# Last batch's value projection, gated residual and output stores split into smaller pieces across PE, ACT, DVE, Pool and SP

A Trainium2 kernel in raw Bass, reviewed for correctness before it was run.

## The reference

~~~python
import numpy as np
import jax
import jax.numpy as jnp
def _softmax(x, axis=-1):
    return jax.nn.softmax(x, axis=axis)
def _gelu(x):
    return jax.nn.gelu(x, approximate=True)
def _silu(x):
    return jax.nn.silu(x)
def _sigmoid(x):
    return jax.nn.sigmoid(x)
def _layernorm(x, axis=-1, eps=1e-05):
    m = jnp.mean(x, axis=axis, keepdims=True)
    v = jnp.var(x, axis=axis, keepdims=True)
    return (x - m) / jnp.sqrt(v + eps)
def _scatter_add(tgt, idx, src, axis=0):
    return tgt.at[idx].add(src)
def _segment_sum(src, seg, n):
    return jax.ops.segment_sum(src, seg, n)
kernel_name = 'mk_adaln_d1_jaxref_r4_645181'
def setup_inputs(seed: int=0):
    np.random.seed(seed)
    _w = jnp.asarray
    def _L0_attn_setup():
        import jax, jax.numpy as jnp
        import numpy as np
        DT_MAX = 10.0
        RATE_EPS = 0.0001
        def _ssm_forward(x, W_in, W_state, W_dt, b_dt, A_log, W_C, D, W_out):
            B, L, d_model = x.shape
            ug = jnp.einsum('bld,ed->ble', x, W_in)
            u, gate = jnp.split(ug, 2, axis=-1)
            b_t = jnp.einsum('bld,nd->bln', u, W_state)
            dt_t = jnp.minimum(jax.nn.softplus(jnp.einsum('bld,nd->bln', u, W_dt) + b_dt), DT_MAX)
            rate = jax.nn.softplus(A_log) + RATE_EPS
            decay = jnp.clip(jnp.exp(-dt_t * rate), 0.0, 1.0)
            def step(h, inp):
                d_t, bt = inp
                h = d_t * h + (1.0 - d_t) * bt
                return (h, h)
            h0 = jnp.zeros((B, b_t.shape[-1]), x.dtype)
            xs = (jnp.swapaxes(decay, 0, 1), jnp.swapaxes(b_t, 0, 1))
            _, hs = jax.lax.scan(step, h0, xs)
            hs = jnp.swapaxes(hs, 0, 1)
            y = jnp.einsum('bln,dn->bld', hs, W_C)
            z = y * jax.nn.silu(gate) + x * D
            return jnp.einsum('bld,ed->ble', z, W_out)
        key = jax.random.key(seed)
        ks = jax.random.split(key, 8)
        B, L, D_MODEL, D_STATE = (4, 512, 256, 128)
        s = lambda fan_in: 1.0 / np.sqrt(fan_in)
        return {'x': jax.random.normal(ks[0], (B, L, D_MODEL), jnp.float32), 'W_in': jax.random.normal(ks[1], (2 * D_MODEL, D_MODEL), jnp.float32) * s(D_MODEL), 'W_state': jax.random.normal(ks[2], (D_STATE, D_MODEL), jnp.float32) * s(D_MODEL), 'W_dt': jax.random.normal(ks[3], (D_STATE, D_MODEL), jnp.float32) * s(D_MODEL), 'b_dt': jax.random.normal(ks[4], (D_STATE,), jnp.float32) * s(D_MODEL), 'A_log': jnp.zeros((D_STATE,), jnp.float32), 'W_C': jax.random.normal(ks[5], (D_MODEL, D_STATE), jnp.float32) * s(D_STATE), 'D': jnp.ones((D_MODEL,), jnp.float32), 'W_out': jax.random.normal(ks[6], (D_MODEL, D_MODEL), jnp.float32) * s(D_MODEL)}
    _L0_attn_in = _L0_attn_setup()
    def _L0_ffn_setup():
        import jax, jax.numpy as jnp
        import numpy as np
        DIM = 256
        def _reference_tuple_inner(x, W_r, W_k, W_v, mu_r, mu_k):
            B, T, C = x.shape
            x_prev = jnp.concatenate([jnp.zeros((B, 1, C), x.dtype), x[:, :-1, :]], axis=1)
            xr = mu_r * x + (1.0 - mu_r) * x_prev
            xk = mu_k * x + (1.0 - mu_k) * x_prev
            r = jax.nn.sigmoid(jnp.einsum('btc,dc->btd', xr, W_r))
            k = jnp.einsum('btc,dc->btd', xk, W_k)
            k_act = jnp.square(jax.nn.relu(k))
            out = r * jnp.einsum('btc,dc->btd', k_act, W_v)
            new_state = x[:, -1, :]
            return (out, new_state)
        key = jax.random.key(seed)
        ks = jax.random.split(key, 6)
        B, T, C = (8, 512, DIM)
        x = jax.random.normal(ks[0], (B, T, C), dtype=jnp.float32)
        s = 1.0 / np.sqrt(C)
        W_r = jax.random.uniform(ks[1], (C, C), jnp.float32, -s, s)
        W_k = jax.random.uniform(ks[2], (C, C), jnp.float32, -s, s)
        W_v = jax.random.uniform(ks[3], (C, C), jnp.float32, -s, s)
        mu_r = jax.random.uniform(ks[4], (C,), jnp.float32)
        mu_k = jax.random.uniform(ks[5], (C,), jnp.float32)
        return {'x': x, 'W_r': W_r, 'W_k': W_k, 'W_v': W_v, 'mu_r': mu_r, 'mu_k': mu_k}
    _L0_ffn_in = _L0_ffn_setup()
    _L0_c = _w((lambda *s: np.random.randn(*s).astype(np.float32) * 0.05)(16, 256))
    _L0_wmod = _w((lambda *s: np.random.randn(*s).astype(np.float32) * 0.05)(256, 6 * 256) * 256 ** (-0.5))
    _d = {'L0_attn_x': _L0_attn_in['x'], 'L0_attn_W_in': _L0_attn_in['W_in'], 'L0_attn_W_state': _L0_attn_in['W_state'], 'L0_attn_W_dt': _L0_attn_in['W_dt'], 'L0_attn_b_dt': _L0_attn_in['b_dt'], 'L0_attn_A_log': _L0_attn_in['A_log'], 'L0_attn_W_C': _L0_attn_in['W_C'], 'L0_attn_D': _L0_attn_in['D'], 'L0_attn_W_out': _L0_attn_in['W_out'], 'L0_ffn_W_r': _L0_ffn_in['W_r'], 'L0_ffn_W_k': _L0_ffn_in['W_k'], 'L0_ffn_W_v': _L0_ffn_in['W_v'], 'L0_ffn_mu_r': _L0_ffn_in['mu_r'], 'L0_ffn_mu_k': _L0_ffn_in['mu_k'], 'L0_c': _L0_c, 'L0_wmod': _L0_wmod}
    _x0 = _d['L0_attn_x']
    _d['L0_attn_x'] = jax.random.normal(jax.random.fold_in(jax.random.key(seed), 1), (16, 512, 256), dtype=_x0.dtype)
    del _x0
    return _d
def reference(L0_attn_x, L0_attn_W_in, L0_attn_W_state, L0_attn_W_dt, L0_attn_b_dt, L0_attn_A_log, L0_attn_W_C, L0_attn_D, L0_attn_W_out, L0_ffn_W_r, L0_ffn_W_k, L0_ffn_W_v, L0_ffn_mu_r, L0_ffn_mu_k, L0_c, L0_wmod):
    def _L0_attn_ref(x, W_in, W_state, W_dt, b_dt, A_log, W_C, D, W_out):
        import jax, jax.numpy as jnp
        import numpy as np
        DT_MAX = 10.0
        RATE_EPS = 0.0001
        def _ssm_forward(x, W_in, W_state, W_dt, b_dt, A_log, W_C, D, W_out):
            B, L, d_model = x.shape
            ug = jnp.einsum('bld,ed->ble', x, W_in)
            u, gate = jnp.split(ug, 2, axis=-1)
            b_t = jnp.einsum('bld,nd->bln', u, W_state)
            dt_t = jnp.minimum(jax.nn.softplus(jnp.einsum('bld,nd->bln', u, W_dt) + b_dt), DT_MAX)
            rate = jax.nn.softplus(A_log) + RATE_EPS
            decay = jnp.clip(jnp.exp(-dt_t * rate), 0.0, 1.0)
            def step(h, inp):
                d_t, bt = inp
                h = d_t * h + (1.0 - d_t) * bt
                return (h, h)
            h0 = jnp.zeros((B, b_t.shape[-1]), x.dtype)
            xs = (jnp.swapaxes(decay, 0, 1), jnp.swapaxes(b_t, 0, 1))
            _, hs = jax.lax.scan(step, h0, xs)
            hs = jnp.swapaxes(hs, 0, 1)
            y = jnp.einsum('bln,dn->bld', hs, W_C)
            z = y * jax.nn.silu(gate) + x * D
            return jnp.einsum('bld,ed->ble', z, W_out)
        return _ssm_forward(x, W_in, W_state, W_dt, b_dt, A_log, W_C, D, W_out)
    def _L0_ffn_ref(x, W_r, W_k, W_v, mu_r, mu_k):
        import jax, jax.numpy as jnp
        import numpy as np
        DIM = 256
        def _reference_tuple_inner(x, W_r, W_k, W_v, mu_r, mu_k):
            B, T, C = x.shape
            x_prev = jnp.concatenate([jnp.zeros((B, 1, C), x.dtype), x[:, :-1, :]], axis=1)
            xr = mu_r * x + (1.0 - mu_r) * x_prev
            xk = mu_k * x + (1.0 - mu_k) * x_prev
            r = jax.nn.sigmoid(jnp.einsum('btc,dc->btd', xr, W_r))
            k = jnp.einsum('btc,dc->btd', xk, W_k)
            k_act = jnp.square(jax.nn.relu(k))
            out = r * jnp.einsum('btc,dc->btd', k_act, W_v)
            new_state = x[:, -1, :]
            return (out, new_state)
        return _reference_tuple_inner(x, W_r, W_k, W_v, mu_r, mu_k)[0]
    x = L0_attn_x
    mod = (_silu(L0_c) @ L0_wmod).reshape(L0_c.shape[0], 6, 1, -1)
    sa, ca, ga, sb, cb, gb = (mod[:, 0], mod[:, 1], mod[:, 2], mod[:, 3], mod[:, 4], mod[:, 5])
    ga = (2 * (ga >= 0) - 1) * jnp.maximum(jnp.abs(ga), 0.25)
    gb = (2 * (gb >= 0) - 1) * jnp.maximum(jnp.abs(gb), 0.25)
    h = _layernorm(x, axis=-1) * (1 + ca) + sa
    x = x + ga * _L0_attn_ref(h, L0_attn_W_in, L0_attn_W_state, L0_attn_W_dt, L0_attn_b_dt, L0_attn_A_log, L0_attn_W_C, L0_attn_D, L0_attn_W_out)
    h = _layernorm(x, axis=-1) * (1 + cb) + sb
    x = x + gb * _L0_ffn_ref(h, L0_ffn_W_r, L0_ffn_W_k, L0_ffn_W_v, L0_ffn_mu_r, L0_ffn_mu_k)
    return x
_drawn_inputs = setup_inputs
def setup_inputs(seed=0):
    import zlib
    import numpy as np
    out = dict(_drawn_inputs(seed))
    spreads = {'L0_attn_A_log': (0.0, 0.8), 'L0_attn_D': (1.0, 0.2)}
    factors = {'L0_attn_b_dt': 8.0,
     'L0_ffn_W_r': 8.0,
     'L0_ffn_W_k': 3.13,
     'L0_ffn_W_v': 2.869,
     'L0_ffn_mu_r': 8.0,
     'L0_ffn_mu_k': 5.186}
    for name, (base, spread) in spreads.items():
        noise = np.random.default_rng([zlib.crc32(name.encode()), seed]).standard_normal(out[name].shape)
        drawn = base * np.exp(spread * noise) if base else spread * noise
        out[name] = jnp.asarray(drawn.astype(out[name].dtype))
    for name, factor in factors.items():
        out[name] = (out[name] * factor).astype(out[name].dtype)
    return out
~~~

## The kernel before

This version passed the check below.

Parts that the change does not touch are left out, as marked.

~~~python
from contextlib import ExitStack
import numpy as np
import concourse.bass as bass
from concourse import mybir
F32 = mybir.dt.float32
F32R = mybir.dt.float32r
BF16 = mybir.dt.bfloat16
ALU = mybir.AluOpType
ACT = mybir.ActivationFunctionType
P = 128
EPS = 1e-5
RATE_EPS = 1e-4
DT_MAX = 10.0
GATE_MIN = 0.25
def before(eng, sem, count):
    if count > 0:
        eng.wait_ge(sem, count)
def adaln_block(nc, x_tok_d, x_ch_d, w_d, wmod_d, c_d, cols_d, ident_d, out_d):
    NB, T, C = x_tok_d.shape
    CH = C // P
    TT = T // P
    NS = P
    EXP_MAX = float(np.expm1(DT_MAX))
    with ExitStack() as ctx:
        def sb(name, shape, dt=F32):
            return ctx.enter_context(nc.sbuf_tensor(name, shape, dt))
        def sem(name):
            return ctx.enter_context(nc.semaphore(name))
# ... lines 29 to 34 left out
        IN_U, DT_STATE, GATE = 0, C, C + 2 * NS
        MIX_K, MIX_R, MIX_V, OUT = 0, C, 2 * C, 3 * C
# ... lines 37 to 59 left out
        KEY, REC = 0, 1
# ... lines 61 to 67 left out
        shift1 = sb("shift1", [P, 2, TT])
        xn1 = sb("xn1", [P, TT, C])
        stats2 = sb("stats2", [P, 2, TT, 6])
        mv2 = sb("mv2", [P, 2, 5, TT])
        rstd2 = sb("rstd2", [P, 2, TT])
        xn2 = sb("xn2", [P, TT, C])
        shift2 = sb("shift2", [P, TT])
        neg_mean2 = sb("neg_mean2", [P, TT])
        h = sb("h", [P, 2, CH, T])
        h_hi = sb("h_hi", [P, CH, T], F32R)
        h_lo = sb("h_lo", [P, CH, T], F32R)
        dt = sb("dt", [P, T])
        decay = sb("decay", [P, T])
        state = sb("state", [P, T])
        state_hi = sb("state_hi", [P, T], F32R)
        state_lo = sb("state_lo", [P, T], F32R)
        silu = sb("silu", [P, CH, T])
        z = sb("z", [P, CH, T])
        z_hi = sb("z_hi", [P, CH, T], F32R)
        z_lo = sb("z_lo", [P, CH, T], F32R)
        prev = sb("prev", [P, 2, CH, T + 1])
        xk = sb("xk", [P, CH, T])
        xk_hi = sb("xk_hi", [P, CH, T], F32R)
        xk_lo = sb("xk_lo", [P, CH, T], F32R)
        xr = sb("xr", [P, CH, T])
        xr_hi = sb("xr_hi", [P, CH, T], F32R)
        xr_lo = sb("xr_lo", [P, CH, T], F32R)
        k_act = sb("k_act", [P, CH, T])
        k_hi = sb("k_hi", [P, CH, T], F32R)
        k_lo = sb("k_lo", [P, CH, T], F32R)
        r_gate = sb("r_gate", [P, CH, T])
        x2 = wmod[:].rearrange("p a b -> p (a b)")[:, 0:2 * CH * T].rearrange("p (q c t) -> p q c t", q=2, c=CH)
        WHOLE, LAST = 2, NB - 1
        slot = [ctx.enter_context(nc.psum_tensor(f"slot{i}", [P, CH, T], F32)) for i in range(4)]
        ps_front, ps_y = slot[0], slot[0]
        ps_o, ps_r = slot[1], slot[1]
        ps_n = slot[2]
        def ps_h(k):
            return slot[1] if 0 < k <= WHOLE else slot[0]
        def ps_gate(k):
            return slot[3] if k <= WHOLE else slot[2]
        def ps_x1(k):
            return (slot[2] if k == 0 else slot[3] if k < LAST else slot[0])[:].rearrange("p a b -> p (a b)").rearrange("p (t c) -> p t c", t=TT)
        def ps_v(k):
            return slot[3] if k < LAST else slot[2]
        def ps_k(k):
            return slot[2] if k < LAST else slot[0]
        s_w, s_wgate, s_wl, s_wy = sem("w_in"), sem("w_gate_in"), sem("w_late_in"), sem("w_y_in")
        s_wmod, s_wmod2, s_cols, s_c, s_id = sem("wmod_first_in"), sem("wmod_rest_in"), sem("cols_in"), sem("c_in"), sem("ident_in")
        s_xt = sems("x_tok_in", 3)
        s_xc = sems("x_ch_in", 2)
        s_out = sems("x2_out", 2)
        zeros_ok, consts_ok, csilu_ok, front_ps, front_ok = sem("zeros_ok"), sem("consts_ok"), sem("csilu_ok"), sem("front_ps"), sem("front_ok")
        mod1_ps, mod1_ok, mod_ps, mod_ok, mod_step = sem("mod1_ps"), sem("mod1_ok"), sem("mod_ps"), sem("mod_ok"), sem("mod_step")
        rate_step, rate_exp, rate_ln, rate_ok = sem("rate_step"), sem("rate_exp"), sem("rate_ln"), sem("rate_ok")
        wsplit_hi, wsplit_lo = sem("wsplit_hi"), sem("wsplit_lo")
        wl_hi_ok, wl_lo_ok, wy_hi_ok, wy_lo_ok = sem("wl_hi_ok"), sem("wl_lo_ok"), sem("wy_hi_ok"), sem("wy_lo_ok")
        mix_step, mix_ok = sem("mix_step"), sem("mix_ok")
        t1_ps, dt_ps, b_ps, g_ps, y_ps, o_ps = sem("t1_ps"), sem("dt_ps"), sem("b_ps"), sem("g_ps"), sem("y_ps"), sem("o_ps")
        t2_ps, t3_half_ps, t3_ps, k_half_ps, k_ps, r_ps, v_half_ps, v_ps = sem("t2_ps"), sem("t3_half_ps"), sem("t3_ps"), sem("k_half_ps"), sem("k_ps"), sem("r_ps"), sem("v_half_ps"), sem("v_ps")
        xn1a_ok, h0_ok, h_ok, hhi_ok, e_ok, l_ok, decay_ok = sem("xn1a_ok"), sem("h0_ok"), sem("h_ok"), sem("hhi_ok"), sem("e_ok"), sem("l_ok"), sem("decay_ok")
        shi_ok, silu_ok, tanh_ok, khi_ok, relu_ok, kact_ok = sem("shi_ok"), sem("silu_ok"), sem("tanh_ok"), sem("khi_ok"), sem("relu_ok"), sem("kact_ok")
        zhi_ok, prev_ok, xkhi_ok, xrhi_ok = sems("zhi_ok"), sems("prev_ok"), sems("xkhi_ok"), sems("xrhi_ok")
        st1_ok, mv1_ok, xn1b_ok = sem("st1_ok"), sem("mv1_ok"), sem("xn1b_ok")
        st2_ok, halves2_ok, spread2_ok, mv2_ok = sem("st2_ok"), sem("halves2_ok"), sem("spread2_ok"), sem("mv2_ok")
        xn2a_ok, xn2b_ok = sem("xn2a_ok"), sem("xn2b_ok")
        shift2_ok, half_k_ok = sem("shift2_ok"), sems("half_k_ok")
        half_relu_ok = sems("half_relu_ok")
        khi_half_ok = sems("khi_half_ok")
        clip_ok, drive_ok, state_ok, yg_ok, rv_ok = sem("clip_ok"), sem("drive_ok"), sem("state_ok"), sem("yg_ok"), sem("rv_ok")
        z_ok, x1_ok, xk_ok, xr_ok, x2_ok = sems("z_ok"), sems("x1_ok"), sems("xk_ok"), sems("xr_ok"), sems("x2_ok")
        spread1_ok, slo_ok, rstd1_ok, shift1_ok, rstd2_ok, first_ok = sem("spread1_ok"), sem("slo_ok"), sem("rstd1_ok"), sem("shift1_ok"), sem("rstd2_ok"), sem("first_ok")
        hlo_ok, zlo_ok, xklo_ok, xrlo_ok, klo_ok = sems("hlo_ok"), sems("zlo_ok"), sems("xklo_ok"), sems("xrlo_ok"), sems("klo_ok")
        def col(j):
            return cols[:, j:j + 1]
        def mod_at(j, k):
            return mod[:, j, k:k + 1]
        def live(k):
            return 0 <= k < NB
        STEPS = range(3, NB + 4)
        def split(k):
# ... lines 149 to 151 left out
        def _(sp):
            def load_tokens(k):
                sp.dma_start(x_tok[:, k % 3], x_tok_d[k].rearrange("(t p) c -> p t c", p=P)).then_inc(s_xt[k % 3], 16)
            def load_channels(k):
                sp.dma_start(x_ch[:, k % 2], x_ch_d[k].rearrange("(c p) t -> p c t", p=P)).then_inc(s_xc[k % 2], 16)
            load_tokens(0)
            w_early_d = w_d[:, 0:CH * 3 * C].rearrange("p (c n) -> p c n", c=CH)
            sp.dma_start(w_early[:, :, 0:GATE], w_early_d[:, :, 0:GATE]).then_inc(s_w, 16)
            wmod_cols = wmod_d.rearrange("(c p) n -> p c n", p=P)
            sp.dma_start(wmod[:, :, 0:2 * C], wmod_cols[:, :, 0:2 * C]).then_inc(s_wmod, 16)
            sp.dma_start(w_early[:, :, GATE:], w_early_d[:, :, GATE:]).then_inc(s_wgate, 16)
            load_tokens(1)
            sp.dma_start(w_y, w_d[:, CH * 7 * C:]).then_inc(s_wy, 16)
            sp.dma_start(wmod[:, :, 2 * C:], wmod_cols[:, :, 2 * C:]).then_inc(s_wmod2, 16)
            load_tokens(2)
            sp.dma_start(w_in[:, CH * 3 * C:CH * 7 * C], w_d[:, CH * 3 * C:CH * 7 * C]).then_inc(s_wl, 16)
            load_channels(0)
            load_channels(1)
            for s in range(0, NB + 4):
                a, b, d = s, s - 1, s - 3
                if live(a + 3) and live(a):
                    sp.wait_ge(xn1a_ok, a + 1)
                    sp.wait_ge(xn1b_ok, a + 1)
                    load_tokens(a + 3)
                if live(d):
                    if d < NB - 1:
                        sp.wait_ge(x2_ok[1], d + 1)
                        sp.wait_ge(x2_ok[0], d + 1)
                        sp.dma_start(out_d[d].rearrange("(c p) t -> p c t", p=P), x2[:, d % 2]).then_inc(s_out[d % 2], 16)
                    else:
                        for c in (0, 1):
                            sp.wait_ge(x2_ok[c], d + 1)
                            sp.dma_start(out_d[d, c * P:(c + 1) * P], x2[:, d % 2, c]).then_inc(s_out[d % 2], 16)
                if live(b) and live(b + 2):
                    sp.wait_ge(x1_ok[0], b + 1)
                    sp.wait_ge(x1_ok[1], b + 1)
                    load_channels(b + 2)
            sp.wait_ge(s_out[0], 16 * (NB // 2))
            sp.wait_ge(s_out[1], 16 * (NB // 2 + 1))
        @block.tensor
        def _(pe):
            def half(outs, w, at, x, c, first=False, last=False):
                for d, out in enumerate(outs):
                    ins = nc.tensor.matmul(out, w[:, c, at + d * P:at + (d + 1) * P], x[:, c, :], start=first, stop=last)
                return ins
            def to_channels(out, x, tiles=range(TT)):
                for c in range(CH):
                    for t in tiles:
                        last = nc.tensor.transpose(out[:, c, t * P:(t + 1) * P], x[:, t, c * P:(c + 1) * P], ident[:])
                return last
            def modulation(first, n, out):
                for j in range(n):
                    for c in range(CH):
                        last = nc.tensor.matmul(out[:, j * NB:(j + 1) * NB], wmod[:, c, (first + j) * P:(first + j + 1) * P],
                                                c_silu[:, c * NB:(c + 1) * NB], start=(c == 0), stop=(c == CH - 1))
                return last
            def keep_warm(out, n):
# ... lines 209 to 305 left out
            first_norm(1)
            modulation(7, 5, slot[2][:, 1, 3 * NB:]).then_inc(mod_ps, 1)
            pe.wait_ge(s_wl, 16)
            attention_out(0, 0)
# ... lines 310 to 333 left out
            for s in STEPS:
                a, b, c, d = s, s - 1, s - 2, s - 3
                if d == LAST:
# ... lines 337 to 339 left out
                    for j in range(CH):
                        for i in range(CH):
                            pe.wait_ge(xk_ok[i], d + 1)
                            last = half([k_out[j]], w_late, MIX_K + j * P, xk, i, first=(i == 0), last=(i == CH - 1))
                        last.then_inc(k_half_ps if j == 0 else k_ps, 1)
                    pe.wait_ge(klo_ok[0], d)
                    half(v_out(d - 1), wl_hi, MIX_V, k_lo, 0)
                    pe.wait_ge(klo_ok[1], d)
                    half(v_out(d - 1), wl_hi, MIX_V, k_lo, 1, last=True).then_inc(v_ps, 1)
                elif live(d):
                    if d == 0:
# ... lines 351 to 366 left out
                if split(c):
                    pe.wait_ge(zlo_ok[1], c - WHOLE + 1)
                    half(o_out, wl_hi, OUT, z_lo, 1, last=True).then_inc(o_ps, 1)
                if live(b) and b > WHOLE:
                    pe.wait_ge(hhi_ok, b)
# ... lines 372 to 381 left out
                if live(d) and d < LAST:
                    pe.wait_ge(xklo_ok[1], d + 1)
                    half(k_out, wl_hi, MIX_K, xk_lo, 1, last=True).then_inc(k_ps, 1)
                if live(b) and b > WHOLE:
                    pe.wait_ge(hlo_ok[0], b)
# ... lines 387 to 391 left out
                if live(d):
                    pe.wait_ge(xrhi_ok[0], d + 1)
                    if not live(c):
                        pe.wait_ge(tanh_ok, d)
                    half(r_out, wl_hi, MIX_R, xr_hi, 0, first=True)
                    half(r_out, wl_lo, MIX_R, xr_hi, 0)
# ... lines 398 to 427 left out
                if live(c) and c < LAST:
                    pe.wait_ge(xn2a_ok, c + 1)
                    if live(b):
                        pe.wait_ge(silu_ok, b + 1)
                        if b == WHOLE:
                            pe.wait_ge(relu_ok, d + 1)
                    else:
                        pe.wait_ge(relu_ok, d + 1)
                    to_channels(ps_n, xn2, range(0, TT // 2))
                if live(d):
                    pe.wait_ge(xrlo_ok[1], d + 1)
                    half(r_out, wl_hi, MIX_R, xr_lo, 1, last=True).then_inc(r_ps, 1)
                if live(c) and c < LAST:
                    pe.wait_ge(xn2b_ok, c + 1)
                    to_channels(ps_n, xn2, range(TT // 2, TT)).then_inc(t3_ps, 1)
                if d == LAST:
                    for done in xr_ok:
                        pe.wait_ge(done, d + 1)
                    for j in range(CH):
                        for i in range(CH):
                            pe.wait_ge(khi_half_ok[i], 1)
                            half([v_out(d)[j]], wl_hi, MIX_V + j * P, k_hi, i, first=(i == 0))
                            half([v_out(d)[j]], wl_lo, MIX_V + j * P, k_hi, i)
                        for i in range(CH):
                            pe.wait_ge(klo_ok[i], d + 1)
                            last = half([v_out(d)[j]], wl_hi, MIX_V + j * P, k_lo, i, last=(i == CH - 1))
                        last.then_inc(v_half_ps if j == 0 else v_ps, 1)
                elif live(d):
                    pe.wait_ge(khi_ok, d + 1)
                    if c == LAST:
                        pe.wait_ge(x2_ok[0], d)
                        pe.wait_ge(x2_ok[1], d)
                    for i in range(CH):
                        half(v_out(d), wl_hi, MIX_V, k_hi, i, first=(i == 0))
                        half(v_out(d), wl_lo, MIX_V, k_hi, i)
                        if c == LAST and i == 0:
                            pe.wait_ge(relu_ok, d + 1)
                            pe.wait_ge(xn2a_ok, c + 1)
                            pe.wait_ge(xn2b_ok, c + 1)
                            for j in range(CH):
                                for t in range(TT):
                                    last = nc.tensor.transpose(ps_n[:, j, t * P:(t + 1) * P], xn2[:, t, j * P:(j + 1) * P], ident[:])
                                last.then_inc(t3_half_ps if j == 0 else t3_ps, 1)
                if live(a):
                    first_norm(a)
# ... lines 473 to 486 left out
                if live(d) and d < LAST - 1:
                    pe.wait_ge(klo_ok[1], d + 1)
                    half(v_out(d), wl_hi, MIX_V, k_lo, 1, last=True).then_inc(v_ps, 1)
                if split(b):
                    pe.wait_ge(zhi_ok[1], b - WHOLE + 1)
# ... lines 492 to 497 left out
        def _(act):
# ... lines 499 to 504 left out
            act.wait_ge(rate_step, 2)
            nc.scalar.activation(rate[:, 1:2], rate[:, 0:1], ACT.Exp, scale=-1.0).then_inc(rate_exp, 1)
            act.wait_ge(rate_exp, 1)
            nc.scalar.activation(rate[:, 2:3], rate[:, 1:2], ACT.Ln, bias=1.0).then_inc(rate_ln, 1)
            def gate(k):
                act.wait_ge(r_ps, k + 1)
                before(act, rv_ok, k)
                nc.scalar.activation(r_gate[:], ps_r[:], ACT.Tanh, scale=0.5).then_inc(tanh_ok, 1)
            def ln1_apply(k):
                act.wait_ge(shift1_ok, k + 1)
# ... lines 515 to 528 left out
            def exponential(k):
                act.wait_ge(dt_ps, k + 1)
                nc.scalar.activation(dt[:], ps_front[:, 0, :], ACT.Exp, bias=col(B_DT)).then_inc(e_ok, 1)
            def decays(k):
                act.wait_ge(clip_ok, k + 1)
                nc.scalar.activation(dt[:], dt[:], ACT.Ln, bias=1.0).then_inc(l_ok, 1)
                act.wait_ge(l_ok, k + 1)
                before(act, state_ok, k)
                if k == 0:
                    act.wait_ge(rate_ok, 1)
                nc.scalar.activation(decay[:], dt[:], ACT.Exp, scale=rate[:, 0:1]).then_inc(decay_ok, 1)
            def rounded_xk(k, i):
                act.wait_ge(xk_ok[i], k + 1)
# ... lines 542 to 559 left out
            for at in (MIX_K, MIX_R):
                nc.scalar.copy(wl_hi[:, :, at:at + C], w_late[:, :, at:at + C]).then_inc(wl_hi_ok, 1)
            act.wait_ge(t1_ps, 2)
            modulated(1, 0)
# ... lines 564 to 570 left out
            for at in (MIX_V, OUT):
                nc.scalar.copy(wl_hi[:, :, at:at + C], w_late[:, :, at:at + C]).then_inc(wl_hi_ok, 1)
            act.wait_ge(s_wy, 16)
            nc.scalar.copy(wy_hi[:], w_y).then_inc(wy_hi_ok, 1)
# ... lines 575 to 593 left out
            for s in STEPS:
# ... lines 595 to 637 left out
                if live(d):
# ... lines 639 to 644 left out
                    if d < LAST:
                        nc.scalar.activation(k_hi[:], k_act[:], ACT.Square).then_inc(khi_ok, 1)
                    else:
                        for i in range(CH):
                            act.wait_ge(k_half_ps if i == 0 else k_ps, 1 if i == 0 else d + 1)
                            nc.scalar.activation(k_act[:, i], ps_k(d)[:, i], ACT.Relu).then_inc(half_relu_ok[i], 1)
                            act.wait_ge(half_relu_ok[i], 1)
                            nc.scalar.activation(k_hi[:, i], k_act[:, i], ACT.Square).then_inc(khi_half_ok[i], 1)
                            nc.scalar.activation(k_act[:, i], k_act[:, i], ACT.Square).then_inc(half_k_ok[i], 1)
                if live(b):
                    if b > WHOLE:
                        gate_silu(b)
                if c == LAST:
                    act.wait_ge(shift2_ok, 1)
                    act.wait_ge(t3_ps, c)
                    for t in range(TT // 2, TT):
                        last = nc.scalar.activation(xn2[:, t, :], ps_x1(c)[:, t, :], ACT.Identity, bias=shift2[:, t:t + 1], scale=rstd2[:, c % 2, t:t + 1])
                    last.then_inc(xn2b_ok, 1)
                if live(d) and d < LAST:
                    nc.scalar.activation(k_act[:], k_act[:], ACT.Square).then_inc(kact_ok, 1)
                if live(d) and c < LAST or d == LAST:
                    gate(d)
                if live(c) and c < LAST:
                    act.wait_ge(t3_ps, c + 1)
                    before(act, xk_ok[0], c)
                    previous(KEY, 0, c)
                    before(act, xr_ok[0], c)
                    previous(REC, 0, c).then_inc(prev_ok[0], 1)
                if split(b):
                    act.wait_ge(z_ok[0], b + 1)
                    before(act, o_ps, b)
                    nc.scalar.copy(z_hi[:, 0], z[:, 0]).then_inc(zhi_ok[0], 1)
                if live(c) and c < LAST:
                    before(act, xr_ok[1], c)
                    previous(REC, 1, c)
                    before(act, xk_ok[1], c)
                    previous(KEY, 1, c).then_inc(prev_ok[1], 1)
                if c == LAST:
                    act.wait_ge(t3_half_ps, 1)
                    act.wait_ge(xk_ok[0], c)
                    previous(KEY, 0, c).then_inc(prev_ok[0], 1)
# ... lines 686 to 696 left out
        def _(dve):
# ... lines 698 to 705 left out
            def mean_variance(st, mv, st_ok, halves_ok, spread_ok, mv_ok, k):
                dve.wait_ge(st_ok, k + 1)
                nc.vector.tensor_tensor(mv[:, 2, :], st[:, :, 1], st[:, :, 4], ALU.subtract)
                nc.vector.scalar_tensor_tensor(mv[:, 3, :], st[:, :, 2], EPS * C, st[:, :, 5], ALU.add, ALU.add).then_inc(halves_ok, 1)
                dve.wait_ge(halves_ok, k + 1)
                nc.vector.scalar_tensor_tensor(mv[:, 0, :], mv[:, 2, :], -0.5, st[:, :, 1], ALU.mult, ALU.add)
                if k == LAST:
                    nc.vector.scalar_tensor_tensor(neg_mean2[:], mv[:, 2, :], 0.5, st[:, :, 1], ALU.mult, ALU.subtract)
                nc.vector.scalar_tensor_tensor(mv[:, 4, :], mv[:, 2, :], 0.25, mv[:, 2, :], ALU.mult, ALU.mult).then_inc(spread_ok, 1)
                dve.wait_ge(spread_ok, k + 1)
                nc.vector.scalar_tensor_tensor(mv[:, 1, :], mv[:, 3, :], 1.0 / C, mv[:, 4, :], ALU.mult, ALU.add).then_inc(mv_ok, 1)
            def ln1_stats(k):
                dve.wait_ge(s_xt[k % 3], 16 * (k // 3 + 1))
# ... lines 719 to 735 left out
            def rest_of_modulation():
# ... lines 737 to 743 left out
                nc.vector.scalar_tensor_tensor(mod[:, GATE1:GATE1 + CH, :], gate_sgn[:, 0:CH], -1.0, gate_abs[:, 0:CH], ALU.add, ALU.mult)
                nc.vector.scalar_tensor_tensor(mod[:, GATE2:GATE2 + CH, :], gate_sgn[:, 6:6 + CH], -1.0, gate_abs[:, 6:6 + CH], ALU.add, ALU.mult).then_inc(mod_ok, 1)
                for mix, mu in ((KEY, MU_K), (REC, MU_R)):
                    for i in range(CH):
# ... lines 748 to 751 left out
                last.then_inc(mix_ok, 1)
            def residual(k, i):
                nc.vector.scalar_tensor_tensor(x2[:, k % 2, i], ps_v(k)[:, i], mod_at(GATE2 + i, k), x1[:, k % 3, i, :], ALU.mult, ALU.add).then_inc(x2_ok[i], 1)
            def after_attention(k):
                dve.wait_ge(o_ps, k + 1)
                dve.wait_ge(s_xc[k % 2], 16 * (k // 2 + 1))
                for i in (1, 0):
                    before(dve, x2_ok[i], k - 2)
                    nc.vector.scalar_tensor_tensor(x1[:, k % 3, i, :], ps_o[:, i, :], mod_at(GATE1 + i, k), x_ch[:, k % 2, i, :], ALU.mult, ALU.add).then_inc(x1_ok[i], 1)
            def mixed(x, mix, i, k, done):
                nc.vector.scalar_tensor_tensor(x[:, i, :], ps_n[:, i, :], mix_now[:, mix, i, k:k + 1], prev[:, mix, i, 0:T], ALU.mult, ALU.add).then_inc(done, 1)
            def clipped(k):
                dve.wait_ge(e_ok, k + 1)
                nc.vector.tensor_scalar(dt[:], dt[:], EXP_MAX, None, ALU.min).then_inc(clip_ok, 1)
            def driven(k):
                dve.wait_ge(decay_ok, k + 1)
                dve.wait_ge(b_ps, k + 1)
                nc.vector.scalar_tensor_tensor(ps_front[:, 1, :], decay[:], 1.0, ps_front[:, 1, :], ALU.subtract, ALU.mult).then_inc(drive_ok, 1)
            def scanned(k):
                dve.wait_ge(drive_ok, k + 1)
                if split(k - 1):
                    dve.wait_ge(slo_ok, k - WHOLE)
                else:
                    before(dve, y_ps, k)
                nc.vector.tensor_tensor_scan(state[:], decay[:], ps_front[:, 1, :], 0.0, ALU.mult, ALU.subtract).then_inc(state_ok, 1)
            def gated(k):
                dve.wait_ge(y_ps, k + 1)
                dve.wait_ge(silu_ok, k + 1)
                nc.vector.tensor_tensor(ps_y[:], silu[:], ps_y[:], ALU.mult).then_inc(yg_ok, 1)
                dve.wait_ge(yg_ok, k + 1)
                dve.wait_ge(h_ok, k + 1)
                for i in range(CH):
                    if split(k - 1):
                        dve.wait_ge(zlo_ok[i], k - WHOLE)
                    else:
                        before(dve, o_ps, k)
                    nc.vector.scalar_tensor_tensor(z[:, i, :], h[:, k % 2, i, :], col(D0 + i), ps_y[:, i, :], ALU.mult, ALU.add).then_inc(z_ok[i], 1)
            def after_transpose(k):
                dve.wait_ge(t2_ps, k + 1)
# ... lines 791 to 816 left out
            dve.wait_ge(s_cols, 16)
            nc.vector.tensor_scalar(rate[:, 1:2], col(A_LOG), -1.0, None, ALU.mult).then_inc(rate_step, 1)
            dve.wait_ge(rate_step, 1)
            nc.vector.tensor_tensor(rate[:, 0:1], rate[:, 1:2], col(A_LOG), ALU.max).then_inc(rate_step, 1)
# ... lines 821 to 824 left out
            chained(mod_step, nc.vector.tensor_copy(mod[:, 0:4, :], slot[2][:, 0, 0:4 * NB].rearrange("p (j b) -> p j b", b=NB)))
            nc.vector.tensor_scalar(mod[:, 2:4, :], mod[:, 2:4, :], 1.0, None, ALU.add).then_inc(mod1_ok, 1)
            dve.wait_ge(front_ok, 1)
            nc.vector.tensor_copy(wf_hi[:, :, 0:2 * NS], w_front[:])
# ... lines 829 to 833 left out
            dve.wait_ge(rate_ln, 1)
            nc.vector.tensor_scalar(rate[:, 0:1], col(A_LOG), 0.0, RATE_EPS, ALU.max, ALU.add).then_inc(rate_step, 1)
            dve.wait_ge(rate_step, 3)
            nc.vector.tensor_tensor(rate[:, 0:1], rate[:, 0:1], rate[:, 2:3], ALU.add).then_inc(rate_step, 1)
            dve.wait_ge(rate_step, 4)
            nc.vector.tensor_scalar(rate[:, 0:1], rate[:, 0:1], -1.0, None, ALU.mult).then_inc(rate_ok, 1)
            ln1_stats(1)
            clipped(0)
# ... lines 842 to 872 left out
            for s in STEPS:
                a, b, c, d = s, s - 1, s - 2, s - 3
                if live(b) and b > WHOLE:
                    scanned(b)
                if live(c):
                    normalised(c)
                if live(b):
                    gated(b)
                if live(c) and c < LAST:
                    mixing(c, 0)
                    mixing(c, 1)
                if c == LAST:
                    mixing_last(c)
                if live(a + 2):
                    ln1_stats(a + 2)
                if d == LAST:
                    for i in (1,):
                        dve.wait_ge(half_k_ok[i], 1)
                        dve.wait_ge(khi_half_ok[i], 1)
                        dve.wait_ge(v_ps, d)
                        nc.vector.tensor_tensor(k_lo[:, i], k_act[:, i], k_hi[:, i].bitcast(F32), ALU.subtract).then_inc(klo_ok[i], 1)
                    dve.wait_ge(tanh_ok, d + 1)
                    dve.wait_ge(s_out[d % 2], 16 * (d // 2))
                    for i, v_done in ((0, v_half_ps), (1, v_ps)):
                        dve.wait_ge(v_done, 1 if i == 0 else d + 1)
                        nc.vector.scalar_tensor_tensor(ps_v(d)[:, i], r_gate[:, i], 1.0, ps_v(d)[:, i], ALU.add, ALU.mult).then_inc(rv_ok, 1)
                        dve.wait_ge(rv_ok, d + 1 + i)
                        residual(d, i)
                elif live(d):
                    dve.wait_ge(v_ps, d + 1)
                    dve.wait_ge(tanh_ok, d + 1)
                    nc.vector.scalar_tensor_tensor(ps_v(d)[:], r_gate[:], 1.0, ps_v(d)[:], ALU.add, ALU.mult).then_inc(rv_ok, 1)
                if live(a + 2):
                    ln1_mean_variance(a + 2)
                if b == LAST:
                    after_attention(b)
                if live(d) and d < LAST:
                    dve.wait_ge(rv_ok, d + 1)
                    before(dve, s_out[d % 2], 16 * (d // 2))
                    for i in range(CH):
                        residual(d, i)
                if live(b) and b < LAST:
                    after_attention(b)
                if live(a + 1):
                    ln1_apply(a + 1)
                if live(a):
# ... lines 919 to 924 left out
        def _(pool):
            def low_part(lo, x, hi, there, used, done, k):
                pool.wait_ge(there, k + 1)
                before(pool, used, k)
                nc.gpsimd.tensor_tensor(lo, x, hi.bitcast(F32), ALU.subtract).then_inc(done, 1)
            def ln1_scale(k):
                pool.wait_ge(mv1_ok, k + 1)
                before(pool, xn1a_ok, k - 1)
                before(pool, xn1b_ok, k - 1)
                nc.gpsimd.tensor_scalar(spread1[:, k % 2, 0, :], mv1[:, k % 2, :, 0], -1.0, None, ALU.mult)
                nc.gpsimd.tensor_scalar(spread1[:, k % 2, 1, :], mv1[:, k % 2, :, 1], EPS, None, ALU.add).then_inc(spread1_ok, 1)
                pool.wait_ge(spread1_ok, k + 1)
                nc.gpsimd.tensor_tensor(rstd1[:, k % 2], spread1[:, k % 2, 1, :], half_neg[:], ALU.pow).then_inc(rstd1_ok, 1)
                pool.wait_ge(rstd1_ok, k + 1)
                nc.gpsimd.tensor_tensor(shift1[:, k % 2], spread1[:, k % 2, 0, :], rstd1[:, k % 2], ALU.mult).then_inc(shift1_ok, 1)
            def weight_low_part(n, at):
                pool.wait_ge(wl_hi_ok, n)
                nc.gpsimd.tensor_tensor(wl_lo[:, :, at:at + C], w_late[:, :, at:at + C], wl_hi[:, :, at:at + C].bitcast(F32), ALU.subtract).then_inc(wl_lo_ok, 1)
            nc.gpsimd.memset(zeros[:], 0.0).then_inc(zeros_ok, 1)
            pool.wait_ge(consts_ok, 1)
            def second_scale(k):
                pool.wait_ge(mv2_ok, k + 1)
                before(pool, xn2a_ok, k - 1)
                before(pool, xn2b_ok, k - 1)
                nc.gpsimd.tensor_tensor(rstd2[:, k % 2], mv2[:, k % 2, 1, :], half_neg[:], ALU.pow).then_inc(rstd2_ok, 1)
                if k == LAST:
                    pool.wait_ge(rstd2_ok, k + 1)
                    nc.gpsimd.tensor_tensor(shift2[:], neg_mean2[:], rstd2[:, k % 2], ALU.mult).then_inc(shift2_ok, 1)
                if k == 0:
                    pool.wait_ge(mix_ok, 1)
                for x_done in (*xk_ok, *xr_ok):
                    before(pool, x_done, k)
                nc.gpsimd.tensor_copy(prev[:, :, :, 0], mix_first[:, :, :, k]).then_inc(first_ok, 1)
            def low_state(k):
                pool.wait_ge(shi_ok, k - WHOLE + 1)
                pool.wait_ge(y_ps, k)
                nc.gpsimd.tensor_tensor(state_lo[:], state[:], state_hi[:].bitcast(F32), ALU.subtract).then_inc(slo_ok, 1)
            def low_h(k):
                for i in range(CH):
                    pool.wait_ge(hhi_ok, k)
                    pool.wait_ge(g_ps, k)
                    nc.gpsimd.tensor_tensor(h_lo[:, i], h[:, k % 2, i], h_hi[:, i].bitcast(F32), ALU.subtract).then_inc(hlo_ok[i], 1)
            ln1_scale(0)
            ln1_scale(1)
# ... lines 969 to 975 left out
            weight_low_part(4, OUT)
            pool.wait_ge(wy_hi_ok, 1)
            nc.gpsimd.tensor_tensor(wy_lo[:], w_y, wy_hi[:].bitcast(F32), ALU.subtract).then_inc(wy_lo_ok, 1)
            for s in STEPS:
                a, b, c, d = s, s - 1, s - 2, s - 3
# ... lines 981 to 989 left out
                if c == LAST:
                    low_part(xr_lo[:, 1], xr[:, 1], xr_hi[:, 1], xrhi_ok[1], r_ps, xrlo_ok[1], d)
                if live(c):
                    second_scale(c)
                if live(d) and c != LAST:
                    low_part(xr_lo[:, 1], xr[:, 1], xr_hi[:, 1], xrhi_ok[1], r_ps, xrlo_ok[1], d)
                if split(b) and b > WHOLE:
                    low_state(b)
                if live(a + 1):
                    ln1_scale(a + 1)
                if d == LAST:
                    pool.wait_ge(half_k_ok[0], 1)
                    pool.wait_ge(khi_half_ok[0], 1)
                    pool.wait_ge(v_ps, d)
                    nc.gpsimd.tensor_tensor(k_lo[:, 0], k_act[:, 0], k_hi[:, 0].bitcast(F32), ALU.subtract).then_inc(klo_ok[0], 1)
                elif live(d):
                    for i in range(CH):
                        low_part(k_lo[:, i], k_act[:, i], k_hi[:, i], kact_ok, v_ps, klo_ok[i], d)
                if split(b):
                    for i in range(CH):
                        pool.wait_ge(zhi_ok[i], b - WHOLE + 1)
                        pool.wait_ge(o_ps, b)
                        nc.gpsimd.tensor_tensor(z_lo[:, i], z[:, i], z_hi[:, i].bitcast(F32), ALU.subtract).then_inc(zlo_ok[i], 1)
def kernel(**inputs):
    import concourse.bacc as bacc
    from concourse.bass_utils import run_bass_kernel_spmd
    a = {name.replace("L0_", "").replace("attn_", "").replace("ffn_", ""): np.asarray(v) for name, v in inputs.items()}
    C = a["x"].shape[2]
    def halves(w):
        return w.reshape(-1, P, w.shape[1]).transpose(1, 0, 2).reshape(P, -1)
    x = np.ascontiguousarray(a["x"])
    arrays = {
        "x_tok": x,
        "x_ch": np.ascontiguousarray(x.transpose(0, 2, 1)),
        "weights": np.ascontiguousarray(np.concatenate([
            halves(np.concatenate([a["W_in"][:C], a["W_dt"].T, a["W_state"].T, a["W_in"][C:].T], axis=1)),
            halves(np.concatenate([a["W_k"].T, a["W_r"].T, a["W_v"].T, a["W_out"].T], axis=1)),
# ... lines 1027 to 1036 left out
    aps = [nc.dram_tensor(name, v.shape, F32, kind="ExternalInput").ap() for name, v in arrays.items()]
    out = nc.dram_tensor("x2_out", arrays["x_ch_in"].shape, F32, kind="ExternalOutput").ap()
# ... lines 1039 to 1042 left out
~~~

## The change

The change shortens the tail of the last batch, where no later work hides the chain from value matmul to output store. ACT folds the second gate into the receptance, producing `r_last = (tanh + 1) * gate2`, so only a multiply and an add remain after the value matmul. Channel half 1 is computed as two 256-column pieces in two different PSUM slots, so DVE can finish one piece while PE fills the other. Pool does the residual add of channel half 0, and SP issues three stores, each as soon as its piece is ready.

~~~diff
--- before.py
+++ after.py
@@ -82,8 +82,10 @@
         state_hi = sb("state_hi", [P, T], F32R)
         state_lo = sb("state_lo", [P, T], F32R)
         silu = sb("silu", [P, CH, T])
         z = sb("z", [P, CH, T])
+        rv = sb("rv", [P, T])
+        r_last = sb("r_last", [P, CH, T])
         z_hi = sb("z_hi", [P, CH, T], F32R)
         z_lo = sb("z_lo", [P, CH, T], F32R)
         prev = sb("prev", [P, 2, CH, T + 1])
         xk = sb("xk", [P, CH, T])
@@ -111,8 +113,10 @@
         def ps_v(k):
             return slot[3] if k < LAST else slot[2]
         def ps_k(k):
             return slot[2] if k < LAST else slot[0]
+        quarter = [slice(0, T // 2), slice(T // 2, T)]
+        v_end = [ps_v(LAST)[:, 1, 0:T // 2], ps_v(LAST - 1)[:, 1, T // 2:]]
         s_w, s_wgate, s_wl, s_wy = sem("w_in"), sem("w_gate_in"), sem("w_late_in"), sem("w_y_in")
         s_wmod, s_wmod2, s_cols, s_c, s_id = sem("wmod_first_in"), sem("wmod_rest_in"), sem("cols_in"), sem("c_in"), sem("ident_in")
         s_xt = sems("x_tok_in", 3)
         s_xc = sems("x_ch_in", 2)
@@ -126,8 +130,9 @@
         t1_ps, dt_ps, b_ps, g_ps, y_ps, o_ps = sem("t1_ps"), sem("dt_ps"), sem("b_ps"), sem("g_ps"), sem("y_ps"), sem("o_ps")
         t2_ps, t3_half_ps, t3_ps, k_half_ps, k_ps, r_ps, v_half_ps, v_ps = sem("t2_ps"), sem("t3_half_ps"), sem("t3_ps"), sem("k_half_ps"), sem("k_ps"), sem("r_ps"), sem("v_half_ps"), sem("v_ps")
         xn1a_ok, h0_ok, h_ok, hhi_ok, e_ok, l_ok, decay_ok = sem("xn1a_ok"), sem("h0_ok"), sem("h_ok"), sem("hhi_ok"), sem("e_ok"), sem("l_ok"), sem("decay_ok")
         shi_ok, silu_ok, tanh_ok, khi_ok, relu_ok, kact_ok = sem("shi_ok"), sem("silu_ok"), sem("tanh_ok"), sem("khi_ok"), sem("relu_ok"), sem("kact_ok")
+        scaled_ok = sem("scaled_ok")
         zhi_ok, prev_ok, xkhi_ok, xrhi_ok = sems("zhi_ok"), sems("prev_ok"), sems("xkhi_ok"), sems("xrhi_ok")
         st1_ok, mv1_ok, xn1b_ok = sem("st1_ok"), sem("mv1_ok"), sem("xn1b_ok")
         st2_ok, halves2_ok, spread2_ok, mv2_ok = sem("st2_ok"), sem("halves2_ok"), sem("spread2_ok"), sem("mv2_ok")
         xn2a_ok, xn2b_ok = sem("xn2a_ok"), sem("xn2b_ok")
@@ -178,17 +183,20 @@
                         sp.wait_ge(x2_ok[1], d + 1)
                         sp.wait_ge(x2_ok[0], d + 1)
                         sp.dma_start(out_d[d].rearrange("(c p) t -> p c t", p=P), x2[:, d % 2]).then_inc(s_out[d % 2], 16)
                     else:
-                        for c in (0, 1):
-                            sp.wait_ge(x2_ok[c], d + 1)
-                            sp.dma_start(out_d[d, c * P:(c + 1) * P], x2[:, d % 2, c]).then_inc(s_out[d % 2], 16)
+                        sp.wait_ge(x2_ok[1], d + 1)
+                        sp.dma_start(out_d[d, P:, quarter[0]], x2[:, d % 2, 1, quarter[0]]).then_inc(s_out[d % 2], 16)
+                        sp.wait_ge(x2_ok[0], d + 1)
+                        sp.dma_start(out_d[d, :P], x2[:, d % 2, 0]).then_inc(s_out[d % 2], 16)
+                        sp.wait_ge(x2_ok[1], d + 2)
+                        sp.dma_start(out_d[d, P:, quarter[1]], x2[:, d % 2, 1, quarter[1]]).then_inc(s_out[d % 2], 16)
                 if live(b) and live(b + 2):
                     sp.wait_ge(x1_ok[0], b + 1)
                     sp.wait_ge(x1_ok[1], b + 1)
                     load_channels(b + 2)
             sp.wait_ge(s_out[0], 16 * (NB // 2))
-            sp.wait_ge(s_out[1], 16 * (NB // 2 + 1))
+            sp.wait_ge(s_out[1], 16 * (NB // 2 + 2))
         @block.tensor
         def _(pe):
             def half(outs, w, at, x, c, first=False, last=False):
                 for d, out in enumerate(outs):
@@ -442,17 +450,27 @@
                     to_channels(ps_n, xn2, range(TT // 2, TT)).then_inc(t3_ps, 1)
                 if d == LAST:
                     for done in xr_ok:
                         pe.wait_ge(done, d + 1)
-                    for j in range(CH):
+                    for j in (0,):
                         for i in range(CH):
                             pe.wait_ge(khi_half_ok[i], 1)
                             half([v_out(d)[j]], wl_hi, MIX_V + j * P, k_hi, i, first=(i == 0))
                             half([v_out(d)[j]], wl_lo, MIX_V + j * P, k_hi, i)
                         for i in range(CH):
                             pe.wait_ge(klo_ok[i], d + 1)
                             last = half([v_out(d)[j]], wl_hi, MIX_V + j * P, k_lo, i, last=(i == CH - 1))
-                        last.then_inc(v_half_ps if j == 0 else v_ps, 1)
+                        last.then_inc(v_half_ps, 1)
+                    pe.wait_ge(x2_ok[0], d)
+                    pe.wait_ge(x2_ok[1], d)
+                    for q in range(2):
+                        at = MIX_V + P
+                        for i in range(CH):
+                            nc.tensor.matmul(v_end[q], wl_hi[:, i, at:at + P], k_hi[:, i, quarter[q]], start=(i == 0), stop=False)
+                            nc.tensor.matmul(v_end[q], wl_lo[:, i, at:at + P], k_hi[:, i, quarter[q]], start=False, stop=False)
+                        for i in range(CH):
+                            last = nc.tensor.matmul(v_end[q], wl_hi[:, i, at:at + P], k_lo[:, i, quarter[q]], start=False, stop=(i == CH - 1))
+                        last.then_inc(v_ps, 1)
                 elif live(d):
                     pe.wait_ge(khi_ok, d + 1)
                     if c == LAST:
                         pe.wait_ge(x2_ok[0], d)
@@ -661,10 +679,17 @@
                         last = nc.scalar.activation(xn2[:, t, :], ps_x1(c)[:, t, :], ACT.Identity, bias=shift2[:, t:t + 1], scale=rstd2[:, c % 2, t:t + 1])
                     last.then_inc(xn2b_ok, 1)
                 if live(d) and d < LAST:
                     nc.scalar.activation(k_act[:], k_act[:], ACT.Square).then_inc(kact_ok, 1)
-                if live(d) and c < LAST or d == LAST:
+                if live(d) and c < LAST:
                     gate(d)
+                if d == LAST:
+                    act.wait_ge(r_ps, d + 1)
+                    before(act, rv_ok, d)
+                    for i in range(CH):
+                        nc.scalar.activation(r_gate[:, i], ps_r[:, i], ACT.Tanh, scale=0.5).then_inc(tanh_ok, 1)
+                        act.wait_ge(tanh_ok, d + 1 + i)
+                        nc.scalar.activation(r_last[:, i], r_gate[:, i], ACT.Identity, bias=mod_at(GATE2 + i, d), scale=mod_at(GATE2 + i, d)).then_inc(scaled_ok, 1)
                 if live(c) and c < LAST:
                     act.wait_ge(t3_ps, c + 1)
                     before(act, xk_ok[0], c)
                     previous(KEY, 0, c)
@@ -890,15 +915,18 @@
                         dve.wait_ge(half_k_ok[i], 1)
                         dve.wait_ge(khi_half_ok[i], 1)
                         dve.wait_ge(v_ps, d)
                         nc.vector.tensor_tensor(k_lo[:, i], k_act[:, i], k_hi[:, i].bitcast(F32), ALU.subtract).then_inc(klo_ok[i], 1)
-                    dve.wait_ge(tanh_ok, d + 1)
+                    dve.wait_ge(scaled_ok, 1)
                     dve.wait_ge(s_out[d % 2], 16 * (d // 2))
-                    for i, v_done in ((0, v_half_ps), (1, v_ps)):
-                        dve.wait_ge(v_done, 1 if i == 0 else d + 1)
-                        nc.vector.scalar_tensor_tensor(ps_v(d)[:, i], r_gate[:, i], 1.0, ps_v(d)[:, i], ALU.add, ALU.mult).then_inc(rv_ok, 1)
-                        dve.wait_ge(rv_ok, d + 1 + i)
-                        residual(d, i)
+                    dve.wait_ge(v_half_ps, 1)
+                    nc.vector.tensor_tensor(rv[:], r_last[:, 0], ps_v(d)[:, 0], ALU.mult).then_inc(rv_ok, 1)
+                    dve.wait_ge(scaled_ok, 2)
+                    for q in range(2):
+                        dve.wait_ge(v_ps, d + 1 + q)
+                        nc.vector.tensor_tensor(v_end[q], r_last[:, 1, quarter[q]], v_end[q], ALU.mult).then_inc(rv_ok, 1)
+                        dve.wait_ge(rv_ok, d + 2 + q)
+                        nc.vector.tensor_tensor(x2[:, d % 2, 1, quarter[q]], x1[:, d % 3, 1, quarter[q]], v_end[q], ALU.add).then_inc(x2_ok[1], 1)
                 elif live(d):
                     dve.wait_ge(v_ps, d + 1)
                     dve.wait_ge(tanh_ok, d + 1)
                     nc.vector.scalar_tensor_tensor(ps_v(d)[:], r_gate[:], 1.0, ps_v(d)[:], ALU.add, ALU.mult).then_inc(rv_ok, 1)
@@ -1004,8 +1032,12 @@
                     nc.gpsimd.tensor_tensor(k_lo[:, 0], k_act[:, 0], k_hi[:, 0].bitcast(F32), ALU.subtract).then_inc(klo_ok[0], 1)
                 elif live(d):
                     for i in range(CH):
                         low_part(k_lo[:, i], k_act[:, i], k_hi[:, i], kact_ok, v_ps, klo_ok[i], d)
+                if d == LAST:
+                    pool.wait_ge(rv_ok, d + 1)
+                    pool.wait_ge(s_out[d % 2], 16 * (d // 2))
+                    nc.gpsimd.tensor_tensor(x2[:, d % 2, 0], rv[:], x1[:, d % 3, 0, :], ALU.add).then_inc(x2_ok[0], 1)
                 if split(b):
                     for i in range(CH):
                         pool.wait_ge(zhi_ok[i], b - WHOLE + 1)
                         pool.wait_ge(o_ps, b)
~~~

## The check

The check is the build for the chip, then a run in the instruction-level simulator with its race detector on. The run must end, and the outputs must be finite and agree with the reference within bounds. The ways it can end:

A. it passes
B. a data race: two accesses to the same memory (SBUF, PSUM or DRAM) that nothing orders, a PSUM bank conflict among them
C. a semaphore race: a wait that different increments can meet, or an increment or clear that is not ordered with a wait and can change what the wait sees
D. deadlock or hang: instructions wait on each other for ever, whether the build finds the cycle, the simulator stops, or the run times out
E. NaN or inf turns up in an output or on the way
F. wrong values: finite, but they differ from the reference by more than the check allows
G. a read of memory that was never written or still holds another tile's data, or an access out of bounds
H. the build refuses the kernel: no space, an operand or instruction that the hardware rules do not allow, or a check of the builder such as low-precision accumulation
I. the chip stops the program with an error

## The review, before the run

Constants: NB=16, LAST=15, CH=2, T=512. The new code runs only at s=18 (d=15), because s=19 has nothing live.

**PSUM banks.** Each slot is [P, 2, 512] fp32, which is two banks.
- `v_end[0]` is the first half of slot[2] bank 1, and `v_end[1]` is the second half of slot[3] bank 1.
- While PE fills `v_end[0]`, DVE reads slot[2] bank 0 for `rv`. While PE fills `v_end[1]`, DVE works in slot[2] bank 1. No bank is shared.
- slot[3] last held `ps_v(14)`. `pe.wait_ge(x2_ok[0], d)` and `pe.wait_ge(x2_ok[1], d)` ask for 15, so residual(14) has read it.
- slot[2] was `ps_n`. Its readers are closed by the kept `xr_ok` waits and the earlier `xk_ok` waits.
- Each piece opens with `start=(i == 0)` in a bank with no other open group. Weight columns `MIX_V + P` match the old j=1.

**Counts.**
- `v_ps`: 14 from d=0..13, 15 from the deferred finish of batch 14, then 16 and 17. DVE waits `d + 1 + q` = 16, 17.
- `rv_ok`: 15 before, then 16 (`rv`), 17, 18. Pool waits 16; DVE waits `d + 2 + q` = 17, 18; ACT waits 15 before overwriting `r_gate`.
- `tanh_ok`: 16 and 17 against `d + 1 + i`. This assumes gate(14) still runs in the omitted c == LAST lines. The old condition also skipped d=14, so that is unchanged.
- `scaled_ok`: 1 and 2, both waited by DVE.
- `x2_ok[1]`: 16 and 17, matching SP. `x2_ok[0]`: 16, now from Pool.
- `s_out[1]`: seven stores plus three is 160, matching `16 * (NB // 2 + 2)`. `s_out[0]` stays at 128.

**Mixed producers.** `x2_ok[0]` is incremented by DVE for 0..14 and by Pool for 15. Pool waits for `rv_ok` 16, set by a DVE instruction after residual(14, 0). The passing code already lets a later DVE completion cover earlier ones, as in `mean_variance`. Pool's wait for `s_out[1]` at 112 is already met, since DVE waited for it before producing `rv`; later stores cannot stand in for a missing one.

**Cross-engine data.**
- ACT newly reads `mod` at GATE2. DVE wrote it long before the 15th `rv_ok` that ACT waits for.
- Pool reads `x1[:, 0, 0]`, written by after_attention(15) earlier in DVE order than `rv`.
- `r_last` and `rv` are each written once and then read behind `scaled_ok` and `rv_ok`.
- The in-place multiply on `v_end[q]` is followed by its own `rv_ok` wait before the add.

**Deadlock.** PE finishes r(15) before v(15). ACT's tanh needs r_ps=16 and rv_ok=15. DVE has issued `k_lo[:, 1]` before waiting for `scaled_ok`. Pool issues `k_lo[:, 0]` before waiting for `rv_ok`. PE's x2_ok=15 comes from DVE's step 17. SP's order (half 1 first piece, half 0, half 1 second piece) follows production without a cycle.

**Stores.** The two pieces of `out_d[d, P:]` interleave in DRAM by 1 KiB runs but share no byte. The SBUF sources are disjoint from what DVE and Pool are still writing.

**Numerics and legality.** `tanh*g + g` equals `(tanh + 1)*g`; the remaining product and sum are the same formula. Activation with pointer scale and bias is already used. Each DVE instruction has at most one PSUM input, and Pool touches only SBUF.

**Least trusted place.** SBUF space. The new tensors add 6 KiB per partition, and `x2` already aliases `wmod`, which hints at pressure. The shown tensors sum to about 98.5 KiB; the omitted ones, inferred from use, come to about 93 KiB. That gives roughly 198 KiB against the roughly 208 KiB the Trainium skill's "SBUF — State Buffer" page gives as usable. It fits, but about half rests on inference.

Chances: A 86%, B 3%, C 3%, D 2%, E 0.5%, F 1.5%, G 0.5%, H 3%, I 0.5%.

Forecast: A.

## The result

The version passed the check. It also gave the right result on a Trainium2 chip.

## An earlier try

An earlier version of this change failed with a data race:

~~~text
RaceCondition: Single-core race (core 0)
WRITE(r_gate) without proper synchronization with prior op READ(r_gate) which is DVE instruction #631, but this WRITE is only synchronized with DVE instructions through #630.
Prior Instruction I-4657 : DVE TensorScalarPtr wait:S[tanh_ok]>=15 out=[dt.float32@slot3_set:[[1024, 128], [1, 1024]]] in=[dt.float32@r_gate_set:[[1024, 128], [1, 1024]], 1, dt.float32@slot3_set:[[1024, 128], [1, 1024]]] op0=AluOpType.add reverse0=False op1=AluOpType.mult reverse1=False apply_transpose=False is_tensor_scalar_addr=False is_scalar_tensor_tensor=True is_tensor_tensor_scan=False negate_second_output=False  update:S[rv_ok]++1
Current Instruction I-3418 : ACT Activation wait:S[r_ps]>=16 out=[dt.float32@r_gate_set:[[1024, 128], [1, 512]]] in=[dt.float32@slot1_set:[[1024, 128], [1, 512]], 0, 0.5, 0] func=ActivationFunctionType.Tanh  update:S[tanh_ok]++1
~~~

From that version to this one:

~~~diff
--- before.py
+++ after.py
@@ -109,19 +109,19 @@
         def ps_gate(k):
             return slot[3] if k <= WHOLE else slot[2]
         def ps_x1(k):
             return (slot[2] if k == 0 else slot[3] if k < LAST else slot[0])[:].rearrange("p a b -> p (a b)").rearrange("p (t c) -> p t c", t=TT)
         def ps_v(k):
             return slot[3] if k < LAST else slot[2]
         def ps_k(k):
             return slot[2] if k < LAST else slot[0]
         quarter = [slice(0, T // 2), slice(T // 2, T)]
-        v_end = [slot[2][:, 1, 0:T // 2], slot[1][:, 1, T // 2:]]
+        v_end = [ps_v(LAST)[:, 1, 0:T // 2], ps_v(LAST - 1)[:, 1, T // 2:]]
         s_w, s_wgate, s_wl, s_wy = sem("w_in"), sem("w_gate_in"), sem("w_late_in"), sem("w_y_in")
         s_wmod, s_wmod2, s_cols, s_c, s_id = sem("wmod_first_in"), sem("wmod_rest_in"), sem("cols_in"), sem("c_in"), sem("ident_in")
         s_xt = sems("x_tok_in", 3)
         s_xc = sems("x_ch_in", 2)
         s_out = sems("x2_out", 2)
         zeros_ok, consts_ok, csilu_ok, front_ps, front_ok = sem("zeros_ok"), sem("consts_ok"), sem("csilu_ok"), sem("front_ps"), sem("front_ok")
         mod1_ps, mod1_ok, mod_ps, mod_ok, mod_step = sem("mod1_ps"), sem("mod1_ok"), sem("mod_ps"), sem("mod_ok"), sem("mod_step")
         rate_step, rate_exp, rate_ln, rate_ok = sem("rate_step"), sem("rate_exp"), sem("rate_ln"), sem("rate_ok")
         wsplit_hi, wsplit_lo = sem("wsplit_hi"), sem("wsplit_lo")
@@ -678,18 +678,19 @@
                     for t in range(TT // 2, TT):
                         last = nc.scalar.activation(xn2[:, t, :], ps_x1(c)[:, t, :], ACT.Identity, bias=shift2[:, t:t + 1], scale=rstd2[:, c % 2, t:t + 1])
                     last.then_inc(xn2b_ok, 1)
                 if live(d) and d < LAST:
                     nc.scalar.activation(k_act[:], k_act[:], ACT.Square).then_inc(kact_ok, 1)
                 if live(d) and c < LAST:
                     gate(d)
                 if d == LAST:
                     act.wait_ge(r_ps, d + 1)
+                    before(act, rv_ok, d)
                     for i in range(CH):
                         nc.scalar.activation(r_gate[:, i], ps_r[:, i], ACT.Tanh, scale=0.5).then_inc(tanh_ok, 1)
                         act.wait_ge(tanh_ok, d + 1 + i)
                         nc.scalar.activation(r_last[:, i], r_gate[:, i], ACT.Identity, bias=mod_at(GATE2 + i, d), scale=mod_at(GATE2 + i, d)).then_inc(scaled_ok, 1)
                 if live(c) and c < LAST:
                     act.wait_ge(t3_ps, c + 1)
                     before(act, xk_ok[0], c)
                     previous(KEY, 0, c)
                     before(act, xr_ok[0], c)
~~~

## Which parts matter

Each of these was run through the same check:

- the change without its part at lines 182 to 190 (from `for c in (0, 1):`) of the kernel before: failed with a data race ("RaceCondition: Single-core race (core 0) / WRITE(wmod) without proper synchronization with prior op READ(wmod) that updates x2_out1 to 144, but this WRITE only waited on x2_out1 >= 112. The prior op is SDMA packets on HWDGE queue of SP (qSPDynamicHW) engines 0,1,2,3,4,5,6,7,8,9,10,11,12,13,14,15 (#54 on engine 0). / Prior Instruction I-192 :  SP DMACopy wait:S[x2_ok1]>=16 out=[dt.float32@x2_out_set+2031616:[[512, 128], [1, 512]]] in=[dt.float32@wmod_set+1536:[[3072, 128], [1, 512]]] queue=qSPDynamicHW mode=Copy oob_is_err=True cce_op=AluOpType.bypass sin")
- the change without its part at lines 454 to 667 (from `last.then_inc(v_half_ps if j == 0 else v_ps, 1)`) of the kernel before: deadlocked ("DeadlockException: Deadlock detected! / simulate(): machine quiescent with 5 timeline(s) still parked — deadlock: /   core 0 I-190: parked on SemWait { wait: SyncWait { sync_type: semaphore, id: 204, ant_name: Some("x2_ok1"), wait_mode: sem_ge_imm, wait_value: Some(16), wait_reg: None }, receive_overhead_ns: 0 }")
- the change without its part at lines 894 to 1008 (from `dve.wait_ge(tanh_ok, d + 1)`) of the kernel before: failed with a data race ("RaceCondition: Single-core race (core 0) / READ(r_gate) without proper synchronization with prior op WRITE(r_gate) which is Activation instruction #390, but this READ is only synchronized with Activation instructions through #388. / Prior Instruction I-3422 : ACT Activation out=[dt.float32@r_gate_set+512:[[1024, 128], [1, 512]]] in=[dt.float32@slot1_set+512:[[1024, 128], [1, 512]], 0, 0.5, 0] func=ActivationFunctionType.Tanh  update:S[tanh_ok]++1")

## Why

The new code runs only for d = LAST = 15. It passes because each shared buffer keeps an ordering line and each changed count has a matching wait.

**`r_gate` reuse.** Batch 14's DVE multiply reads `r_gate`, and ACT's batch-15 Tanh overwrites it. `gate(k)` carried `before(act, rv_ok, k)`, and the inlined replacement repeats it as `before(act, rv_ok, d)`. DVE alone increments `rv_ok`, once per batch up to 14, so 15 means that read is over. The earlier try lacked this line and raced there. Its reader waited on `tanh_ok` >= 15, which is batch 14. Its writer carried the wait `r_ps` >= 16, and the tool found it ordered with DVE only through #630, one short of the reader, #631.

**`r_gate` in halves.** ACT now writes it in two instructions, so `tanh_ok` 16 covers half 0 only. The new DVE code waits for `scaled_ok` 1 and then 2 before reading the matching half of `r_last`. With the part that starts at the old DVE wait left out, the run raced on `r_gate_set+512`, which is half 1. That write was #390 and the reader was ordered only through #388. In code order Tanh, Identity, Tanh, these are the two Tanh instructions.

**Output halves.** `x2_ok[1]` now rises twice in the last batch, to 16 and 17. SP stores `quarter[0]` after `d + 1` and `quarter[1]` after `d + 2`. With the old SP loop, the store of all 512 columns went out at `x2_ok1` >= 16. A later write to that memory, which `x2` shares with `wmod`, raced with the store's read. By the code, that write is DVE's second add. The final SP wait of 160 equals seven stores plus three, times 16.

**`v_ps` and the tail chain.** In SP order, the wait for `x2_ok[1]` >= 16 stands before the first of the three stores. In DVE order, the add that supplies it stands behind `scaled_ok` 1, `v_half_ps` 1, `scaled_ok` 2 and `v_ps` 16. PE supplies `v_ps` 16 and 17 from the two `v_end` pieces. With the part from `last.then_inc(v_half_ps if j == 0 else v_ps, 1)` to line 667 left out, the run deadlocked with SP parked on that wait, so DVE's add never completed. The message does not name DVE's wait. The range to line 667 takes in the ACT lines that raise `scaled_ok`, so by the code DVE's first unmet wait is `scaled_ok` 1; `v_ps` 16 lost its source as well.

**PSUM.** `v_end[0]` lies in slot[2] bank 1 and `v_end[1]` in slot[3] bank 1. DVE can therefore work on one piece while PE fills the other in a different bank. slot[3] held batch 14's value product, and PE waits for both `x2_ok` counts to reach 15 before the pieces. By reading, PE's wait for `klo_ok[1]` 16 also stands before the pieces, and DVE raises that count after `residual(14, 1)` in its own order. No run drops the two `x2_ok` waits alone, so whether they are needed by themselves is not shown.

The earlier try placed `v_end[1]` in slot[1], which `ps_r` also uses. By reading, no PE wait orders that matmul after ACT's Tanh of `ps_r[:, 1]`. The reported race was on `r_gate`, so whether the slot move was needed by itself is not run.

**Pool's share.** Pool's add waits for `rv_ok` 16. DVE sets that after its batch-14 residuals and after `after_attention(15)`, so `x2_ok[0]` keeps its order with two producers.

**Not settled.** No run removes the Pool part alone, and none shows how much time the split saves.

## On a chip

This version also gave the right result on a Trainium2 chip, so for that outcome nothing shown remains open. How often it was run there, and whether the shorter tail saves time on the chip, is not shown.

## The review in hindsight

The forecast was right. The step that decided it was counting every changed semaphore over the last batch, among them `v_ps` 16 and 17, `rv_ok` 16 to 18, `x2_ok[1]` 16 and 17, and `s_out[1]` 160. The clause "ACT waits 15 before overwriting `r_gate`" closes exactly the place where the earlier try raced. The left-out runs failed on three of the pairings listed: the split of `tanh_ok`, the two-step `x2_ok[1]`, and the chain from ACT and PE through DVE to SP.

The real flaw is one of weight. The review named SBUF space as the least trusted place and gave the `r_gate` wait a clause among the counts and two passing mentions. The diff shows that wait to be at risk: a call to `gate(d)` was replaced by inline code, so each wait inside the helper had to be copied by hand. About half of the space estimate rested on inference, as the review said, and the build accepted the kernel.

The review also mentions that 16 of `tanh_ok` is now followed by 17, but does not say that 16 has stopped meaning a whole `r_gate`.

## What to carry to other kernels

When a helper call is replaced by inline code for one special trip, list each wait inside the helper and find it again in the inline form; a missing reuse wait was the earlier race here. When one instruction is split into pieces that increment the same semaphore, the first count now covers only the first piece, so recheck each reader of that count, DMA stores included. The store and the consumer left on the old count both raced.
